# A change to a kernel

A Trainium2 kernel in raw Bass for eight cores. Each change is traced through the code before it is run; then its result is given, and at the end why.

## The inputs

From the reference program:

~~~python
kernel_name = 'mk_seq_postln_d1_jaxref_2048_6a10a5'
~~~

The reference program's inputs, by name, type and shape, before any split over the cores:

~~~text
L0_attn_x: float32 [8, 2048, 2048]
L0_attn_nu_log: float32 [256]
L0_attn_theta_log: float32 [256]
L0_attn_B_re: float32 [256, 2048]
L0_attn_B_im: float32 [256, 2048]
L0_attn_C_re: float32 [2048, 256]
L0_attn_C_im: float32 [2048, 256]
L0_attn_D: float32 [2048]
L0_ffn_norm_w: float32 [2048]
L0_ffn_w_gv: float32 [16384, 2048]
L0_ffn_w_out: float32 [2048, 8192]
~~~

## The kernel

This version passes the check below. Parts that the changes do not touch are left out, as marked.

~~~python
import numpy as np
import ml_dtypes
import concourse.bass as bass
import concourse.mybir as mybir
from concourse.bass_utils import run_bass_kernel_spmd
F32 = mybir.dt.float32
BF16 = mybir.dt.bfloat16
F16 = mybir.dt.float16
F8 = mybir.dt.float8e4
I32 = mybir.dt.int32
AF = mybir.ActivationFunctionType
OP = mybir.AluOpType
AX = mybir.AxisListType
D = 2048
T = 2048
NS = 256
OH = 8192
UN = OH // 128
NC = 4
EPS = 1e-5
QB = 127.0
TWO_PI = 6.283185307179586
RND = 1536.0
OPS = {1: 0, 2: 1, 3: 2, 7: 3, 5: 4, 6: 5, 4: 6}
SEMS = ("vec", "act", "pe", "pool", "d_const", "d_rep", "d_iota", "d_b0", "d_b1", "d_c",
# ... lines 26 to 29 left out
class Count:
    def __init__(self, known):
        self.known, self.at, self.n, self.sem = known, {}, {}, {}
    def did(self, sem, *event):
        self.n[sem] = self.n.get(sem, 0) + 1
        if event:
            self.at[event] = (sem, self.n[sem])
        return self.sem[sem], 1
    def landed(self, sem, *event):
        self.n[sem] = self.n.get(sem, 0) + 16
        if event:
            self.at[event] = (sem, self.n[sem])
        return self.sem[sem], 16
    def when(self, *event):
        sem, value = ("vec", 1) if self.known is None else self.known[event]
        return self.sem[sem], value
    def own(self, sem):
        return self.sem[sem], self.n[sem]
def build_program(known=None):
    nc = bass.Bass("TRN2", target_bir_lowering=False)
    C = Count(known)
    did, landed, when, own = C.did, C.landed, C.when, C.own
    x_h = nc.dram_tensor("x", [T, D], F32, kind="ExternalInput").ap()
    B_h = nc.dram_tensor("B", [128, 16, 512], F32, kind="ExternalInput").ap()
    C_h = nc.dram_tensor("C", [128, 4, D], F32, kind="ExternalInput").ap()
    nul_h = nc.dram_tensor("nul", [128, 2], F32, kind="ExternalInput").ap()
    thl_h = nc.dram_tensor("thl", [128, 2], F32, kind="ExternalInput").ap()
    Dv_h = nc.dram_tensor("Dv", [128, D], F32, kind="ExternalInput").ap()
    nw_h = nc.dram_tensor("nw", [128, D], F32, kind="ExternalInput").ap()
    wg_h = nc.dram_tensor("wg", [4 * UN, 128, 1024], F32, kind="ExternalInput").ap()
    wo_h = nc.dram_tensor("wo", [128, 128, 1024], F32, kind="ExternalInput").ap()
# ... lines 61 to 64 left out
    iota_h = nc.inline_tensor(np.tile(np.arange(1, 513, dtype=np.float32), (128, 1)), "iota").ap()
    x1sp = nc.dram_tensor("x1sp", [16, 128, D], F32, kind="Internal").ap()
    h2sp = nc.dram_tensor("h2sp", [NC, 128, UN, 512], BF16, kind="Internal").ap()
    wca = nc.dram_tensor("wca", [4, 2, 128, 8, 2, 768], F8, kind="Internal").ap()
    wcb = nc.dram_tensor("wcb", [4, 2, 128, 8, 2, 1024], F8, kind="Internal").ap()
    out_h = nc.dram_tensor("out", [T, D], F32, kind="ExternalOutput").ap()
    h2st = h2sp.rearrange("(u h) p j t -> h p u j t", h=2)
    WORDS = 53184
    arena = nc.alloc_sbuf_tensor("arena", [128, WORDS], F32)
    ps = nc.alloc_psum_tensor("ps", [128, 4096], F32)
    def f32(at, n):
        return arena[:, at:at + n]
    def f16(at, n):
        return arena[:, at:at + n // 2].bitcast(F16)
    def b16(at, n):
        return arena[:, at:at + n // 2].bitcast(BF16)
    def f8(at, n):
        return arena[:, at:at + n // 4].bitcast(F8)
    def bank(k):
        return ps[:, k * 512:(k + 1) * 512]
    def pair(k):
        return ps[:, k * 1024:(k + 1) * 1024]
    KB = 52352
    c_id, c_ones, c_idh, c_idb = f32(KB, 128), f32(KB + 128, 128), f16(KB + 256, 128), b16(KB + 320, 128)
    slots = f32(KB + 384, 256)
    def col(k, n=1):
        return arena[:, KB + 640 + k:KB + 640 + k + n]
    nul, thl, pA, pB, mag, gam = col(0, 2), col(2, 2), col(4, 2), col(6, 2), col(8, 2), col(10, 2)
    th, nth, thw, nthw = col(14), col(15), col(16), col(17)
# ... lines 94 to 107 left out
    def car(nh, im):
        return col(84 + nh * 2 + im)
    xT = b16(16384, 8192).rearrange("p (a t) -> p a t", a=16)
    CB = b16(20480, 8192).rearrange("p (s d) -> p s d", s=4)
    XR = [f32(at, 2048) for at in (24576, 26624, 28672, 30720)]
    cosT = [f32(32768 + nh * 1024, 512) for nh in range(2)]
    sinT = [f32(32768 + nh * 1024 + 512, 512) for nh in range(2)]
    H = b16(34816, 2048).rearrange("p (s t) -> p s t", s=4)
    t1, t2, t3, t4 = (f32(35840 + 512 * k, 512) for k in range(4))
    DR, NW, HN = f32(37888, 2048), f32(39936, 2048), f32(41984, 2048)
    iota = HN[:, 0:512]
    Q16 = f16(44032, 2048)
    AB = [f32(45056 + 1024 * k, 1024) for k in range(7)]
    def op_at(o, u):
        return o * 4096 + u * 2048
    def operand(o, u):
        return f16(op_at(o, u), 4096)
    BB = [b16(op_at(3, 1), 4096).rearrange("p (a n) -> p a n", a=8),
          b16(op_at(2, 1), 4096).rearrange("p (a n) -> p a n", a=8)]
    QUAD = {(0, 0): 0, (0, 1): 3, (1, 0): 1, (1, 1): 2}
# ... lines 128 to 130 left out
    RAW = [f32(33280 + 1024 * k, 1024) for k in range(3)]
    SGN = [f16(36352 + 512 * k, 1024) for k in range(2)]
    dqrep = f32(37376, 2048)
    MX, MN = b16(39424, 2048), b16(40448, 2048)
    BS1 = [f32(41472 + 1024 * k, 1024) for k in range(2)]
    BY, BU, BG = (f32(43520 + 1024 * k, 1024) for k in range(3))
    H2 = b16(46592, 2048)
    WRAW = [f32(47616 + 1024 * k, 1024) for k in range(2)]
    QW = [f16(49664 + 512 * k, 1024) for k in range(2)]
    SGW = f16(50688, 1024)
    CMB = [f8(51200 + 448 * k, 1792) for k in range(2)]
    WA = [f8(7168 * k, 12288).rearrange("p (m c o n) -> p m c o n", m=8, c=2, o=3) for k in range(2)]
    WBB = [f8(7168 * k + 3072, 16384).rearrange("p (m c o n) -> p m c o n", m=8, c=2, o=4) for k in range(2)]
    MOVA, MOVB = {1: 0, 2: 1, 6: 2}, {3: 0, 7: 1, 5: 2, 4: 3}
    def xs(b, o):
        return f16(14336 + 7168 * b + 1024 * o, 2048)
    ACC = f32(28672, 8192).rearrange("p (u h d) -> p u h d", u=2, h=2)
    Z = [f32(36864 + 2048 * k, 2048) for k in range(4)]
    TF = [f32(45056, 2048), f32(43008, 2048)]
    HR = [arena[:, 47616 + 1024 * k:47616 + 1024 * (k + 1)] for k in range(3)]
    S2R = [f32(50688 + 512 * k, 512) for k in range(2)]
    DG = f32(51712, 512)
    XO = {1: 0, 2: 1, 7: 2, 4: 3, 5: 4, 6: 5, 3: 6}
    NABS = 4 * UN
    NWA = 128
    def wpos(j, place):
        if j < 22:
            k = j * 6 + place
            return [("sum", k)] if k < NWA else []
        if 23 <= j < 63:
            lo, hi = (j - 23) * NWA // 40, (j - 22) * NWA // 40
            places = (0, 2, 3, 5) if hi - lo == 4 else (0, 2, 5)
            return [("item", lo + places.index(place))] if place in places else []
        return []
    WORDER = [one for j in range(UN) for place in range(6) for one in wpos(j, place)]
    def sync_program(s):
        s.dma_start(out=nul, in_=nul_h[:]).then_inc(*landed("d_const"))
        s.dma_start(out=thl, in_=thl_h[:]).then_inc(*landed("d_const"))
        s.dma_start(out=c_id, in_=id_h[:]).then_inc(*landed("d_const"))
        s.dma_start(out=c_idh, in_=idh_h[:]).then_inc(*landed("d_const"))
        s.dma_start(out=c_idb, in_=idb_h[:]).then_inc(*landed("d_const"))
        s.dma_start(out=c_ones, in_=ones_h[:]).then_inc(*landed("d_const", "const"))
        s.dma_start(out=iota, in_=iota_h[:]).then_inc(*landed("d_iota", "iota"))
        for i in range(4):
            s.dma_start(out=XR[i], in_=x_h[i * 128:(i + 1) * 128, :]).then_inc(*landed(f"d_xa{i}", "x", 0, i))
        s.dma_start(out=DR, in_=Dv_h[:]).then_inc(*landed("d_rep"))
        s.dma_start(out=NW, in_=nw_h[:]).then_inc(*landed("d_rep", "rep"))
        for n in range(NABS):
            if n >= 7:
                s.wait_ge(*when("abs", n - 7))
            s.dma_start(out=AB[n % 7], in_=wg_h[n]).then_inc(*landed(f"d_abs{n % 7}", "ld", n))
        def wgload(n):
            if n < 4 * UN:
                s.dma_start(out=RAW[n % 3], in_=wg_h[n]).then_inc(
                    *landed(f"d_w{n % 3}", "w", n))
        def woload(i):
            if i < len(WORDER):
                kind, k = WORDER[i]
                if i >= 2:
                    s.wait_ge(*when("wused", *WORDER[i - 2]))
                s.dma_start(out=WRAW[i % 2], in_=wo_h[k]).then_inc(
                    *landed(f"d_wo{i % 2}", "wo", kind, k))
        s.wait_ge(*when("H", 3, 1))
        s.wait_ge(*when("mix", 3, 3))
        for n in range(3):
            wgload(n)
        s.wait_ge(*when("abs", NABS - 1))
        for n in range(2, 8):
            s.wait_ge(*when("abs", NABS - n))
        woload(0)
        woload(1)
        i = 2
        for j in range(-1, UN - 1):
            for qd in range(4):
                for place in ((), (0, 1, 2), (3,), (4,))[qd]:
                    if j >= 0 and wpos(j, place):
                        woload(i)
                        i += 1
                s.wait_ge(*when("sg", 4 * (j + 1) + qd))
                wgload(4 * (j + 1) + qd + 3)
            if j >= 0 and wpos(j, 5):
                woload(i)
                i += 1
        def waload(n):
            s.dma_start(out=WA[n % 2].rearrange("p m c o n -> p m (c o n)"),
                        in_=wca[n % 8 // 2, n % 2].rearrange("p m c n -> p m (c n)")).then_inc(
                *landed(f"d_wa{n % 2}", "wa", n))
        def wbload(n):
            s.dma_start(out=WBB[n % 2].rearrange("p m c o n -> p m (c o n)"),
                        in_=wcb[n % 8 // 2, n % 2].rearrange("p m c n -> p m (c n)")).then_inc(
                *landed(f"d_wb{n % 2}", "wb", n))
        def hrload(i):
            m, g = i // 4, i % 4
            c, kq = m // 4, m % 4
            j0 = (32 if g >= 2 else 0) + kq * 8 + (g % 2) * 4
            s.dma_start(out=HR[i % 3].bitcast(BF16), in_=h2sp[c][:, j0:j0 + 4, :].rearrange("p j t -> p (j t)")
                        ).then_inc(*landed(f"d_hr{i % 3}", "hr", i))
        s.wait_ge(*when("wc", NWA - 1))
        s.wait_ge(*when("wc", NWA - 2))
        s.wait_ge(*when("cmb", NWA - 1))
        s.wait_ge(*when("h2st", UN - 2, 0))
        s.wait_ge(*when("h2st", UN - 2, 1))
        for i in range(3):
            hrload(i)
        s.wait_ge(*when("mm", UN - 1, 2))
        waload(0)
        wbload(0)
        s.wait_ge(*when("mm", UN - 1, 3))
        waload(1)
        wbload(1)
        s.wait_ge(*when("h2st", UN - 1, 0))
        s.wait_ge(*when("h2st", UN - 1, 1))
        for i in range(3, 7):
            s.wait_ge(*when("q2", i - 3))
            hrload(i)
        s.wait_ge(*when("am2t", 1))
        for i in range(4):
            s.dma_start(out=Z[i], in_=x1sp[i]).then_inc(*landed(f"d_z{i}", "z1", 0, i))
        for n in range(32):
            c, kq, du = n // 8, n % 8 // 2, n % 2
            if n >= 1 and n + 1 < 32:
                s.wait_ge(*when("om", n - 1, 4))
                wbload(n + 1)
            if n + 2 < 32:
                s.wait_ge(*when("om", n, 2))
                s.wait_ge(*when("om", n, 6))
                waload(n + 2)
            for i in range(7 + n * 2, 9 + n * 2):
                if i < 64:
                    s.wait_ge(*when("q2", i - 3))
                    hrload(i)
        for i in range(4):
            for half in range(2):
                s.wait_ge(*when("fin" if half == 0 else "finb", 3, i))
                s.dma_start(out=out_h[(12 + i) * 128:(13 + i) * 128, half * 1024:(half + 1) * 1024],
                            in_=Z[i][:, half * 1024:(half + 1) * 1024]).then_inc(*landed("d_oh", "oh"))
        for i in range(4):
            s.wait_ge(*when("out", 2, i))
        s.wait_ge(*when("oh"))
    def pool_program(g):
        for k in range(2):
            g.dma_start(out=BB[k], in_=B_h[:, 8 * k:8 * k + 8, :]).then_inc(*landed(f"d_b{k}", "b", k))
        g.dma_start(out=CB, in_=C_h[:]).then_inc(*landed("d_c", "c"))
        g.wait_ge(*when("rep"))
        g.tensor_scalar(DR, DR, 1.0, None, OP.add).then_inc(*did("pool", "dr"))
        for c in range(NC):
            for i in range(4):
                g.wait_ge(*when("xt", c, i, 3))
                g.wait_ge(*own("pool"))
                g.tensor_tensor(XR[i], XR[i], DR, OP.mult).then_inc(*did("pool", "xd", c, i))
            for i in range(4):
                k = c * 4 + i
                g.wait_ge(*when("x1", c, i))
                g.dma_start(out=x1sp[k], in_=XR[i]).then_inc(*landed(f"d_st{i}", "x1st", c, i))
                if k:
                    g.wait_ge(*when("q", (k - 1) // 4, (k - 1) % 4))
                if k == 0:
                    g.wait_ge(*when("trig", 3))
                g.tensor_tensor(HN, XR[i], NW, OP.mult).then_inc(*did("pool", "hn", c, i))
                if c + 1 < NC and i:
                    g.wait_ge(*when("x1st", c, i - 1))
                    g.wait_ge(*when("hn", c, i - 1))
                    r0 = (c + 1) * 512 + (i - 1) * 128
                    g.dma_start(out=XR[i - 1], in_=x_h[r0:r0 + 128, :]).then_inc(
                        *landed(f"d_xb{i - 1}", "x", c + 1, i - 1))
            if c + 1 < NC:
                g.wait_ge(*when("x1st", c, 3))
                g.wait_ge(*own("pool"))
                r0 = (c + 1) * 512 + 3 * 128
                g.dma_start(out=XR[3], in_=x_h[r0:r0 + 128, :]).then_inc(*landed("d_xb3", "x", c + 1, 3))
        def combine(k):
            q11, q12, q21, q22 = (QW[k % 2][:, 256 * i:256 * (i + 1)] for i in range(4))
            y11, y21, t2_, y22, t3_, t1_, t4_ = (CMB[k % 2][:, 256 * i:256 * (i + 1)] for i in range(7))
            g.wait_ge(*when("wadd", k))
            if k >= 2:
                g.wait_ge(*when("wc", k - 2))
            g.tensor_tensor(t1_, q12, q11, OP.subtract, saturate=False).then_inc(*did("pool"))
            g.tensor_copy(y11, q11, saturate=False).then_inc(*did("pool"))
            g.tensor_tensor(t3_, q22, q12, OP.subtract, saturate=False).then_inc(*did("pool"))
            g.wait_ge(*own("pool"))
            g.tensor_tensor(t2_, q22, t1_, OP.subtract, saturate=False).then_inc(*did("pool"))
            g.tensor_copy(y21, q21, saturate=False).then_inc(*did("pool"))
            g.tensor_copy(y22, q22, saturate=False).then_inc(*did("pool"))
            g.wait_ge(*own("pool"))
            g.tensor_tensor(t4_, q21, t2_, OP.subtract, saturate=False).then_inc(*did("pool", "cmb", k))
            g.wait_ge(*own("pool"))
            mm, du, ch = k // 4, k // 2 % 2, k % 2
            g.dma_start(out=wca[mm // 8, du][:, mm % 8, ch, :], in_=CMB[k % 2][:, 0:768]).then_inc(
                *landed(f"d_wc{k % 2}"))
            g.dma_start(out=wcb[mm // 8, du][:, mm % 8, ch, :], in_=CMB[k % 2][:, 768:1792]).then_inc(
                *landed(f"d_wc{k % 2}", "wc", k))
        def h2store(j, h):
            g.wait_ge(*when("h2", j, h))
            g.dma_start(out=h2st[h][:, :, j, :], in_=H2[:, h * 1024:(h + 1) * 1024].rearrange(
                "p (u t) -> p u t", u=2)).then_inc(*landed(f"d_h2{h}", "h2st", j, h))
        def combine_at(j, place):
            for kind, k in wpos(j, place):
                if kind == "item":
                    combine(k)
        for j in range(UN + 1):
            if j:
                combine_at(j - 1, 5)
                h2store(j - 1, 0)
            if j < UN:
                combine_at(j, 0)
            if j:
                h2store(j - 1, 1)
            if j < UN:
                combine_at(j, 2)
                combine_at(j, 3)
        for c in range(NC - 1):
            for i in range(4):
                g.wait_ge(*when("fin", c, i))
                k = c * 4 + i
                g.dma_start(out=out_h[k * 128:(k + 1) * 128, :], in_=Z[i]).then_inc(
                    *landed(f"d_out{i}", "out", c, i))
            for i in range(4):
                g.wait_ge(*when("out", c, i))
                g.dma_start(out=Z[i], in_=x1sp[c * 4 + 4 + i]).then_inc(*landed(f"d_zb{i}", "z1", c + 1, i))
    def act_program(a):
        abs_at = [0]
        def abs_sum(count):
            for n in range(abs_at[0], min(abs_at[0] + count, NABS)):
                a.wait_ge(*when("ld", n))
                a.activation(AB[n % 7], AB[n % 7], AF.Abs, accum_out=slots[:, n:n + 1]).then_inc(
                    *did("act", "abs", n))
            abs_at[0] = min(abs_at[0] + count, NABS)
        def x_evict(c, i, g):
            a.wait_ge(*when("xt", c, i, g))
            if c and i == 0 and g == 0:
                a.wait_ge(*when("bu", c - 1, 3))
            a.activation(xT[:, 4 * g:4 * g + 4, i * 128:(i + 1) * 128],
                         bank(4 + g % 2).rearrange("p (a t) -> p a t", a=4), AF.Copy).then_inc(
                *did("act", "xe", c, i, g))
        def q_evict(c, i, kh):
            u, h = c // 2, c % 2
            a.wait_ge(*when("qt", c, i, kh))
            if c == 3:
                a.wait_ge(*when("bu", 3, 3))
            a.activation(operand(QUAD[kh, h], u).rearrange("p (a t) -> p a t", a=8)[:, :, i * 128:(i + 1) * 128],
                         bank(6 + kh).bitcast(F16).rearrange("p (a t) -> p a t", a=8), AF.Copy,
                         bias=-RND).then_inc(*did("act", "qe", c, i, kh))
        def root(c, i):
            k = i % 2
            a.wait_ge(*when("var", c, i))
            a.activation(sq[k], sq[k], AF.Sqrt).then_inc(*did("act", "root", c, i))
# ... lines 377 to 433 left out
        def sign(j, qd):
            if j >= UN:
                return
            n = 4 * j + qd
            dst = (SX11, SX12, SX21, SX22[j % 2])[qd]
            a.wait_ge(*when("w", n))
            if n == 0:
                a.wait_ge(*when("th"))
                a.wait_ge(*when("hn", 3, 3))
            if qd == 0 and j:
                a.wait_ge(*when("mm", j - 1, 1))
                a.wait_ge(*when("S3", j - 1))
            elif qd == 1 and j:
                a.wait_ge(*when("mm", j - 1, 2))
                a.wait_ge(*when("S4", j - 1))
            elif qd == 2 and j:
                a.wait_ge(*when("mm", j - 1, 7))
            elif qd == 3 and j >= 2:
                a.wait_ge(*when("mm", j - 2, 4))
            a.activation(dst, RAW[n % 3], AF.Sign, bias=nth).then_inc(*did("act"))
            if n >= 2:
                a.wait_ge(*when("qa", n - 2))
            a.activation(SGN[n % 2], RAW[n % 3], AF.Sign, bias=th).then_inc(*did("act", "sg", n))
        def wplace(j, place):
            for kind, k in wpos(j, place):
                raw = WRAW[WORDER.index((kind, k)) % 2]
                a.wait_ge(*when("wo", kind, k))
                if kind == "sum":
# ... lines 462 to 466 left out
                if k >= 2:
                    a.wait_ge(*when("cmb", k - 2))
                a.activation(QW[k % 2], raw, AF.Sign, bias=nthw).then_inc(*did("act"))
                if k:
# ... lines 471 to 474 left out
        for j in range(UN + 1):
            if j < UN:
                a.wait_ge(*when("mm", j, 1))
                if j >= 2:
                    a.wait_ge(*when("h2", j - 2, 0))
# ... lines 480 to 488 left out
            wplace(j, 0)
            a.wait_ge(*when("mm", j, 6))
            if j:
                a.wait_ge(*when("h2", j - 1, 0))
            a.activation(BY, pair(j % 2), AF.Copy).then_inc(*did("act", "y", j))
            wplace(j, 2)
            sign(j + 1, 1)
            a.wait_ge(*when("g11", j))
            a.activation(BS1[j % 2], BS1[j % 2], AF.Silu).then_inc(*did("act", "silu11", j))
            wplace(j, 3)
            sign(j + 1, 2)
            a.wait_ge(*when("mm", j, 5))
            if j:
                a.wait_ge(*when("h2", j - 1, 1))
            a.activation(BU, pair(j % 2), AF.Copy).then_inc(*did("act", "u", j))
            sign(j + 1, 3)
            wplace(j, 5)
        def s2rep(c):
            a.wait_ge(*when("s2mm", c))
            if c >= 2:
                a.wait_ge(*when("hs", (c - 1) * 16 - 1))
            else:
                a.wait_ge(*when("wc", NWA - 1))
                a.wait_ge(*when("wc", NWA - 2))
            a.activation(S2R[c % 2], bank(0) if c == 0 else bank(4), AF.Copy).then_inc(*did("act", "s2r", c))
        def round2(i):
            a.wait_ge(*when("hs", i))
            a.activation(HR[i % 3].bitcast(F16), TF[i % 2 if i < 4 else 0], AF.Copy, bias=RND).then_inc(*did("act", "rd", i))
        def root2(c, i):
            a.wait_ge(*when("var2", c, i))
            a.activation(sq2[i], sq2[i], AF.Sqrt).then_inc(*did("act", "root2", c, i))
        def final(c, i):
            a.wait_ge(*when("nm", c, i))
            z_ = Z[i] if c < 3 else Z[i][:, 0:1024]
            a.activation(z_, z_, AF.Identity, bias=nm2[i], scale=rc2[i]).then_inc(*did("act", "fin", c, i))
        s2rep(0)
        for i in range(4):
            round2(i)
        for n in range(32):
            m, c = n // 2, n // 8
            if n % 8 == 5 and c + 1 < NC:
                s2rep(c + 1)
            if n % 8 == 5 and c:
                for i in range(4):
                    root2(c - 1, i)
            if m + 1 < 16:
                if n % 2 == 0:
                    for i in range(3):
                        round2(4 * (m + 1) + i)
                else:
                    round2(4 * (m + 1) + 3)
            if n % 8 == 5 and c:
                for i in range(4):
                    final(c - 1, i)
        root2(3, 0)
        for i in range(4):
            if i < 3:
                root2(3, i + 1)
            final(3, i)
    def pe_program(t):
        def x_transpose(c, i):
            t.wait_ge(*when("x", c, i))
            for g in range(4):
                n = (c * 4 + i) * 4 + g
                if n >= 2:
                    t.wait_ge(*when("xe", (n - 2) // 16, (n - 2) // 4 % 4, (n - 2) % 4))
                for k in range(4):
                    at = (4 * g + k) * 128
                    r = t.transpose(bank(4 + g % 2)[:, k * 128:(k + 1) * 128], XR[i][:, at:at + 128], c_id)
                r.then_inc(*did("pe", "xt", c, i, g))
        def q_transpose(c, i):
            t.wait_ge(*when("q", c, i))
            k0 = c * 4 + i
            for kh in range(2):
                if k0:
                    t.wait_ge(*when("qe", (k0 - 1) // 4, (k0 - 1) % 4, kh))
                for k in range(8):
                    at = (8 * kh + k) * 128
                    r = t.transpose(bank(6 + kh).bitcast(F16)[:, k * 128:(k + 1) * 128], Q16[:, at:at + 128], c_idh)
                r.then_inc(*did("pe", "qt", c, i, kh))
        def mix(c, i):
            if i == 0:
                t.wait_ge(*when("H", c, 1))
                if c == 0:
                    t.wait_ge(*when("c"))
            else:
                t.wait_ge(*when("z", c, i - 1))
            for dg in range(4):
                for st in range(4):
                    r = t.matmul(bank(dg), H[:, st, i * 128:(i + 1) * 128], CB[:, st, dg * 512:(dg + 1) * 512],
                                 start=(st == 0), stop=(st == 3))
            r.then_inc(*did("pe", "mix", c, i))
# ... lines 581 to 615 left out
        def lhs(j, p):
            return {1: SX11, 2: SX12, 3: SS4[j % 2], 4: SX22[j % 2], 5: SS1, 6: SS2, 7: SX21}[p]
        def gv(j, p):
            dst = pair({1: j % 2, 3: j % 2, 5: j % 2, 6: j % 2, 2: 2, 4: 3, 7: 3}[p])
            for kt in range(8):
                for u in range(2):
                    r = t.matmul(dst[:, u * 512:(u + 1) * 512], lhs(j, p)[:, kt * 128:(kt + 1) * 128],
                                 operand(OPS[p], u)[:, kt * 512:(kt + 1) * 512],
                                 start=(kt == 0 and p in (1, 2, 7)), stop=(kt == 7), skip_group_check=p in (3, 4, 5, 6))
            r.then_inc(*did("pe", "mm", j, p))
        for c in range(NC):
            t.wait_ge(*when("dqr", c))
# ... lines 628 to 667 left out
        def s2mm(c):
            t.wait_ge(*when("diag2", c))
            if c == 0:
                t.wait_ge(*when("g12", UN - 2))
            t.matmul(bank(0) if c == 0 else bank(4), c_ones, DG, start=True, stop=True).then_inc(
                *did("pe", "s2mm", c))
        def om(n, p):
            dst = pair({1: n % 2, 3: n % 2, 5: n % 2, 6: n % 2, 2: 2, 4: 3, 7: 3}[p])
            x_ = xs(n // 2 % 2, XO[p])
            for mm in range(8):
                w_ = WA[n % 2][:, mm, :, MOVA[p], :] if p in MOVA else WBB[n % 2][:, mm, :, MOVB[p], :]
                for u in range(2):
                    r = t.matmul(dst[:, u * 512:(u + 1) * 512].rearrange("p (c n) -> p c n", c=2),
                                 x_[:, (mm * 2 + u) * 128:(mm * 2 + u + 1) * 128], w_,
                                 start=(mm == 0 and p in (1, 2, 7)), stop=(mm == 7),
                                 skip_group_check=p in (3, 4, 5, 6))
            r.then_inc(*did("pe", "om", n, p))
# ... lines 685 to 691 left out
        for n in range(33):
            m = n // 2
            if n < 32:
                t.wait_ge(*when("wa", n))
                t.wait_ge(*when("q2", 4 * m + 1))
                if n == 0:
                    t.wait_ge(*when("s2r", 0))
# ... lines 699 to 709 left out
            if n == 0:
                t.wait_ge(*when("q2", 3))
                om(n, 2)
            t.wait_ge(*when("C2", m, 2))
            t.wait_ge(*when("a11a", n))
            om(n, 6)
            if n:
                t.wait_ge(*when("a11b", n - 1))
                if n % 8 == 5 and n // 8 + 1 < NC:
                    s2mm(n // 8 + 1)
                    t.wait_ge(*when("s2r", n // 8 + 1))
# ... lines 721 to 730 left out
    def vec_program(v):
        def after():
            v.wait_ge(*own("vec"))
        v.wait_ge(*when("p2"))
        v.tensor_scalar(pB, pB, 1.0, None, OP.add).then_inc(*did("vec", "v1"))
        v.wait_ge(*when("p3"))
        v.tensor_scalar(pA, nul, 0.0, None, OP.max).then_inc(*did("vec"))
        after()
        v.tensor_tensor(pA, pA, pB, OP.add).then_inc(*did("vec", "v3"))
        v.wait_ge(*when("p7"))
        v.tensor_scalar(gam, gam, -1.0, 1.0, OP.mult, OP.add).then_inc(*did("vec"))
        after()
        v.tensor_scalar(gam, gam, 0.0, None, OP.max).then_inc(*did("vec", "v5"))
        v.wait_ge(*when("theta"))
        v.wait_ge(*when("iota"))
        v.tensor_scalar(thl, thl, 1.0 / TWO_PI, None, OP.mult).then_inc(*did("vec"))
# ... lines 747 to 753 left out
            v.tensor_copy(t2.bitcast(I32), t1).then_inc(*did("vec"))
# ... lines 755 to 757 left out
            v.tensor_copy(t3, t2.bitcast(I32)).then_inc(*did("vec"))
            after()
            v.tensor_tensor(t1, t1, t3, OP.subtract).then_inc(*did("vec"))
            after()
            v.scalar_tensor_tensor(t3, t1, 0.5, t1, OP.is_gt, OP.subtract).then_inc(*did("vec", "frac", k))
# ... lines 763 to 772 left out
            v.scalar_tensor_tensor(t1, br, g, co, OP.mult, OP.mult).then_inc(*did("vec"))
            v.wait_ge(*when("bu", c, 2 + nh))
            v.scalar_tensor_tensor(t2, bi, g, si, OP.mult, OP.mult).then_inc(*did("vec"))
            v.scalar_tensor_tensor(t3, br, g, si, OP.mult, OP.mult).then_inc(*did("vec"))
            v.scalar_tensor_tensor(t4, bi, g, co, OP.mult, OP.mult).then_inc(*did("vec"))
            after()
            v.tensor_tensor(t1, t1, t2, OP.add).then_inc(*did("vec"))
            v.tensor_tensor(t3, t3, t4, OP.subtract).then_inc(*did("vec"))
            after()
            v.tensor_tensor_scan(t2, a_col, t1, 0.0 if c == 0 else car(nh, 0), OP.mult, OP.add).then_inc(*did("vec"))
            v.tensor_tensor_scan(t4, a_col, t3, 0.0 if c == 0 else car(nh, 1), OP.mult, OP.add).then_inc(*did("vec"))
            after()
            v.tensor_tensor(t1, t2, co, OP.mult).then_inc(*did("vec"))
            v.tensor_tensor(t3, t4, si, OP.mult).then_inc(*did("vec"))
# ... lines 787 to 789 left out
            v.tensor_tensor(H[:, nh, :], t1, t3, OP.add).then_inc(*did("vec"))
            v.tensor_tensor(car(nh, 0), t1[:, 511:512], t3[:, 511:512], OP.add).then_inc(*did("vec"))
            after()
            v.tensor_tensor(t1, t4, co, OP.mult).then_inc(*did("vec"))
            v.tensor_tensor(t3, t2, si, OP.mult).then_inc(*did("vec"))
            after()
            v.tensor_tensor(H[:, 2 + nh, :], t1, t3, OP.subtract).then_inc(*did("vec"))
            v.tensor_tensor(car(nh, 1), t1[:, 511:512], t3[:, 511:512], OP.subtract).then_inc(*did("vec", "H", c, nh))
# ... lines 798 to 801 left out
            v.tensor_tensor(XR[i], XR[i], ps[:, 0:2048], OP.add).then_inc(*did("vec", "z", c, i))
# ... lines 803 to 808 left out
            v.tensor_scalar(sq[k][:, 0:1], mv[k][:, 1:2], EPS, None, OP.add).then_inc(*did("vec"))
# ... lines 810 to 812 left out
        def norm_apply(c, i):
            k = i % 2
            v.wait_ge(*when("root", c, i))
            v.reciprocal(rc[k], sq[k]).then_inc(*did("vec"))
            after()
            v.tensor_tensor(rr[k], sq[k][:, 0:1], rc[k][:, 1:2], OP.mult).then_inc(*did("vec"))
            v.tensor_scalar(XR[i], XR[i], mv[k][:, 0:1], rc[k][:, 0:1], OP.subtract, OP.mult).then_inc(
                *did("vec", "x1", c, i))
# ... lines 821 to 825 left out
            v.tensor_reduce(mabs[k], HN, AX.X, OP.max, apply_absolute_value=True).then_inc(*did("vec"))
            after()
            v.tensor_scalar(a_i, mabs[k], rr[k], 1e-5, OP.mult, OP.max).then_inc(*did("vec"))
# ... lines 829 to 831 left out
            v.tensor_scalar(sc[k], tmpc[k], rr[k], QB, OP.mult, OP.mult).then_inc(*did("vec"))
# ... lines 833 to 835 left out
            v.tensor_scalar(Q16, HN, sc[k], RND, OP.mult, OP.add).then_inc(*did("vec", "q", c, i))
# ... lines 837 to 863 left out
            v.tensor_tensor(T1, Y12, Y11, OP.subtract).then_inc(*did("vec"))
            after()
            v.tensor_tensor(T2, Y22, T1, OP.subtract).then_inc(*did("vec"))
            v.tensor_tensor(Y12, Y22, Y12, OP.subtract).then_inc(*did("vec"))
            after()
            v.tensor_tensor(T4, Y21, T2, OP.subtract).then_inc(*did("vec", "T4"))
# ... lines 870 to 872 left out
        v.tensor_scalar(th, bank(7)[:, 0:1], 1.0 / (D * 2.0 * OH), 1e-5, OP.mult, OP.max).then_inc(*did("vec"))
        after()
        v.tensor_scalar(nth, th, -0.5, None, OP.mult).then_inc(*did("vec"))
        after()
        v.tensor_scalar(th, th, 0.5, None, OP.mult).then_inc(*did("vec", "th"))
        after()
        def qadd(j, qd):
            if j >= UN:
                return
            n = 4 * j + qd
            dst = (SX11, SX12, SX21, SX22[j % 2])[qd]
            v.wait_ge(*when("sg", n))
            v.tensor_tensor(dst, dst, SGN[n % 2], OP.add).then_inc(*did("vec", "qa", n))
        def combos(j):
            after()
            if j:
                v.wait_ge(*when("mm", j - 1, 5))
            v.tensor_tensor(SS1, SX21, SX22[j % 2], OP.add).then_inc(*did("vec", "S1", j))
            after()
            if j:
                v.wait_ge(*when("mm", j - 1, 6))
            v.tensor_tensor(SS2, SS1, SX11, OP.subtract).then_inc(*did("vec", "S2", j))
            v.tensor_tensor(SX21, SX11, SX21, OP.subtract).then_inc(*did("vec", "S3", j))
            after()
            if j >= 2:
                v.wait_ge(*when("mm", j - 2, 3))
            v.tensor_tensor(SS4[j % 2], SX12, SS2, OP.subtract).then_inc(*did("vec", "S4", j))
        def wadd(j, place):
            for kind, k in wpos(j, place):
                if kind == "item":
                    v.wait_ge(*when("wused", kind, k))
                    v.tensor_tensor(QW[k % 2], QW[k % 2], SGW, OP.add).then_inc(*did("vec", "wadd", k))
        def wabs(j, place):
            for kind, k in wpos(j, place):
                if kind == "sum":
                    v.wait_ge(*when("wo", kind, k))
                    v.tensor_reduce(slots[:, k:k + 1], WRAW[WORDER.index((kind, k)) % 2], AX.X, OP.add,
                                    apply_absolute_value=True).then_inc(*did("vec", "wused", kind, k))
        def largest(lo, hi, part):
            after()
            v.tensor_tensor(MX[:, lo:hi], MX[:, lo:hi], H2[:, lo:hi], OP.max).then_inc(*did("vec"))
            v.tensor_tensor(MN[:, lo:hi], MN[:, lo:hi], H2[:, lo:hi], OP.min).then_inc(*did("vec"))
            after()
            v.tensor_scalar(MN[:, lo:hi], MN[:, lo:hi], -1.0, None, OP.mult).then_inc(*did("vec"))
            after()
            v.tensor_tensor(MX[:, lo:hi], MX[:, lo:hi], MN[:, lo:hi], OP.max).then_inc(*did("vec", "mx2", part))
        qadd(0, 0)
        v.wait_ge(*when("dqr", 3))
        v.tensor_scalar(dqrep, dqrep, th, 1.0 / QB, OP.mult, OP.mult).then_inc(*did("vec"))
        v.tensor_scalar(dqv, am, th, 1.0 / QB, OP.mult, OP.mult).then_inc(*did("vec", "dqv"))
        qadd(0, 1)
        qadd(0, 2)
        for j in range(UN + 1):
            if j:
                v.wait_ge(*when("mm", j - 1, 7))
                v.wait_ge(*when("u", j - 1))
                v.tensor_tensor(BU, BU, pair(3), OP.add).then_inc(*did("vec", "c22", j - 1))
# ... lines 930 to 932 left out
            if j:
                wadd(j - 1, 5)
                v.wait_ge(*when("mm", j - 1, 3))
                after()
                v.tensor_tensor(BG, pair((j - 1) % 2), dqrep[:, 1024:2048], OP.mult).then_inc(*did("vec", "g12", j - 1))
                v.wait_ge(*when("mm", j - 1, 4))
                v.wait_ge(*when("y", j - 1))
                v.tensor_tensor(BY, BY, pair(3), OP.add).then_inc(*did("vec", "c21", j - 1))
# ... lines 941 to 944 left out
                v.tensor_tensor(H2[:, 0:1024], BY, BS1[(j - 1) % 2], OP.mult).then_inc(*did("vec", "h2", j - 1, 0))
# ... lines 946 to 954 left out
                v.tensor_tensor(H2[:, 1024:2048], BU, BG, OP.mult).then_inc(*did("vec", "h2", j - 1, 1))
            if j == UN:
                break
            qadd(j + 1, 0)
            v.wait_ge(*when("mm", j, 2))
            v.wait_ge(*when("s1", j))
            v.tensor_tensor(BS1[j % 2], BS1[j % 2], pair(2), OP.add).then_inc(*did("vec", "c11", j))
            after()
            v.tensor_tensor(BS1[j % 2], BS1[j % 2], dqrep[:, 0:1024], OP.mult).then_inc(*did("vec", "g11", j))
            if j == 22:
                v.wait_ge(*when("wused", "sum", NWA - 1))
                v.wait_ge(*when("wused", "sum", NWA - 2))
                v.reduce_sum(wtot, slots[:, 0:NWA], axis=AX.X).then_inc(*did("vec", "osum"))
                v.wait_ge(*when("otot"))
                v.tensor_scalar(thw, pair(3)[:, 0:1], 1.0 / (D * float(OH)), 1e-5, OP.mult, OP.max).then_inc(
                    *did("vec"))
                after()
                v.tensor_scalar(nthw, thw, -0.5, None, OP.mult).then_inc(*did("vec"))
                after()
                v.tensor_scalar(thw, thw, 0.5, None, OP.mult).then_inc(*did("vec", "thw"))
# ... lines 975 to 978 left out
                v.tensor_tensor(MX, MX if j > 1 else H2, H2, OP.max).then_inc(*did("vec"))
# ... lines 980 to 983 left out
                after()
                v.tensor_tensor(MN, MN if j > 1 else H2, H2, OP.min).then_inc(*did("vec", "mxn", j - 1))
        def scales2(part):
            tiles = [(4, 0, 0)] if part == 0 else [(6, 0, 2), (6, 4, 1), (7, 0, 3)]
            v.wait_ge(*when("mxt", part))
            for where, k, c in tiles:
                v.tensor_reduce(s2c[:, c * 4:c * 4 + 4],
                                bank(where).bitcast(BF16).rearrange("p (k t) -> p k t", k=8)[:, k:k + 4, :],
                                AX.X, OP.max).then_inc(*did("vec", "am2t", part))
            lo, hi = (0, 4) if part == 0 else (4, 16)
            s_, d_, q_ = s2c[:, lo:hi], dq2[:, lo:hi], dqv[:, lo:hi]
            after()
            v.tensor_tensor(d_, s_, q_, OP.mult).then_inc(*did("vec"))
            after()
            v.tensor_scalar(d_, d_, 1e-5, None, OP.max).then_inc(*did("vec"))
            after()
            v.reciprocal(s_, d_).then_inc(*did("vec"))
            after()
            v.tensor_tensor(s_, s_, q_, OP.mult).then_inc(*did("vec"))
            after()
            v.tensor_scalar(s_, s_, QB, None, OP.mult).then_inc(*did("vec"))
            v.tensor_scalar(d_, d_, thw, 0.5 / QB, OP.mult, OP.mult).then_inc(*did("vec"))
        def diag2(c):
            if c:
                v.wait_ge(*when("s2mm", c - 1))
            after()
            for i in range(4):
                n = c * 4 + i
                v.tensor_scalar(DG[:, i * 128:(i + 1) * 128], c_id, s2c[:, n:n + 1], None, OP.mult).then_inc(
                    *did("vec", "diag2", c))
        def scale2(i):
            m = i // 4
            v.wait_ge(*when("hr", i))
            if i == 0:
                v.wait_ge(*when("h2st", UN - 1, 0))
                v.wait_ge(*when("h2st", UN - 1, 1))
            if i % 16 == 0:
                v.wait_ge(*when("s2r", m // 4))
            if i >= 4:
                v.wait_ge(*when("rd", i - 1))
            elif i >= 2:
                v.wait_ge(*when("rd", i - 2))
            tf = TF[i % 2 if i < 4 else 0]
            for half in range(2):
                src = HR[i % 3].bitcast(BF16).rearrange("p (j t) -> p j t", j=4)[:, 2 * half:2 * half + 2, :]
                rep = S2R[m // 4 % 2].rearrange("p (o t) -> p o t", o=1).broadcast_to([128, 2, 512])
                v.tensor_tensor(tf[:, half * 1024:(half + 1) * 1024].rearrange("p (j t) -> p j t", j=2), src, rep,
                                OP.mult).then_inc(*did("vec", "hs", i))
        def whole2(i):
            m, g = i // 4, i % 4
            kh, mm = g // 2, (g % 2) * 4
            v.wait_ge(*when("rd", i))
            if m >= 2:
                v.wait_ge(*when("om", 2 * (m - 2) + 1, 4))
            elif m == 0 and g == 0:
                v.wait_ge(*when("mm", UN - 1, 4))
            for h in range(2):
                src = HR[i % 3].bitcast(F16).rearrange("p (j u h t) -> p j u h t", j=4, u=2, h=2)[:, :, :, h, :]
                dst = xs(m % 2, 2 * h + kh).rearrange("p (j u t) -> p j u t", j=8, u=2)[:, mm:mm + 4, :, :]
                v.tensor_scalar(dst, src, -RND, None, OP.add).then_inc(*did("vec", "q2", i))
        def combos2(m, first):
            X11, X12, X21, X22, S1, S2, S4 = (xs(m % 2, o) for o in range(7))
            after()
            if first:
                v.tensor_tensor(S1, X21, X22, OP.add).then_inc(*did("vec", "C2", m, 1))
                after()
                v.tensor_tensor(S2, S1, X11, OP.subtract).then_inc(*did("vec", "C2", m, 2))
            else:
                v.tensor_tensor(S4, X12, S2, OP.subtract).then_inc(*did("vec", "C2", m, 3))
                v.tensor_tensor(X21, X11, X21, OP.subtract).then_inc(*did("vec", "C2", m, 4))
        def acc(n, h, dh):
            at = (n % 2) * 1024 + dh * 512
            return ACC[:, :, h, at:at + 512]
        def take(n, p, bankpair, h, dh, name, first):
            src = pair(bankpair).rearrange("p (u d) -> p u d", u=2)
            v.wait_ge(*when("om", n, p))
            after()
            if first:
                v.tensor_copy(acc(n, h, dh), src).then_inc(*did("vec", name, n))
            else:
                v.tensor_tensor(acc(n, h, dh), acc(n, h, dh), src, OP.add).then_inc(*did("vec", name, n))
        stat2 = [slots[:, 24 * i:24 * i + 24] for i in range(4)]
        def residual(c, du, i):
            n = c * 4 + i
            z_ = Z[i][:, du * 1024:(du + 1) * 1024]
            v.wait_ge(*when("z1", c, i))
            v.scalar_tensor_tensor(z_, ACC[:, i // 2, i % 2, du * 1024:(du + 1) * 1024], dq2[:, n:n + 1], z_,
                                   OP.mult, OP.add).then_inc(*did("vec", "res", c, du))
        def half_stats(i, du):
            for g in range(2 * du, 2 * du + 2):
                v.bn_stats(stat2[i][:, 6 * g:6 * g + 6], Z[i][:, 512 * g:512 * (g + 1)]).then_inc(*did("vec"))
        def last_var(c, i):
            after()
            v.bn_aggr(mv2[i], stat2[i]).then_inc(*did("vec"))
            after()
            v.tensor_scalar(sq2[i], mv2[i][:, 1:2], EPS / 4, None, OP.add).then_inc(*did("vec", "var2", c, i))
        def last_stats(c, i):
            after()
            if i == 0 and c:
                v.wait_ge(*when("fin", c - 1, 3))
            half_stats(i, 0)
            half_stats(i, 1)
            last_var(c, i)
        def last_cols(c, i):
            v.wait_ge(*when("root2", c, i))
            v.reciprocal(rc2[i], sq2[i]).then_inc(*did("vec"))
            after()
            v.scalar_tensor_tensor(nm2[i], mv2[i][:, 0:1], -1.0, rc2[i], OP.mult, OP.mult).then_inc(
                *did("vec", "nm", c, i))
# ... lines 1093 to 1107 left out
        for n in range(33):
# ... lines 1109 to 1134 left out
                if even:
                    whole2(4 * m + 4)
                    scale2(4 * m + 5)
                else:
                    whole2(4 * m + 7)
            if n % 8 == 7:
                after()
                residual(c, 0, 0)
                residual(c, 0, 2)
            if n:
                take(n, 6, n % 2, 1, 0, "a21a", f1)
            if more:
                if even:
                    whole2(4 * m + 5)
                    scale2(4 * m + 6)
                else:
                    combos2(m + 1, True)
            if n % 8 == 7:
                residual(c, 0, 1)
                residual(c, 0, 3)
            if n % 8 == 0 and c:
                residual(c - 1, 1, 0)
                residual(c - 1, 1, 2)
            if 1 <= n % 8 <= 4 and c:
                last_stats(c - 1, n % 8 - 1)
            if n % 8 == 5 and c:
                for i in range(4):
                    last_cols(c - 1, i)
            take(n, 2, 2, 0, 0, "a11b", False)
            if more and not even:
                combos2(m + 1, False)
            if n % 8 == 0 and c:
                residual(c - 1, 1, 1)
                residual(c - 1, 1, 3)
            if n == 31:
                after()
                v.wait_ge(*when("fin", 2, 3))
                for i in range(4):
                    half_stats(i, 0)
            if n % 8 == 4 and c + 1 < NC:
                diag2(c + 1)
        def last_apply(i):
            z_ = Z[i][:, 1024:2048]
            after()
            v.tensor_scalar(z_, z_, rc2[i], nm2[i], OP.mult, OP.add).then_inc(*did("vec", "finb", 3, i))
        for i in range(4):
            after()
            residual(3, 1, i)
            after()
            half_stats(i, 1)
            last_var(3, i)
            if i:
                last_cols(3, i - 1)
                last_apply(i - 1)
        last_cols(3, 3)
        last_apply(3)
    held = [nc.semaphore(name) for name in SEMS]
# ... lines 1192 to 1199 left out
    for one in reversed(held):
        one.__exit__(None, None, None)
    return nc, C.at
_CACHE = {}
def kernel(L0_attn_x, L0_attn_nu_log, L0_attn_theta_log, L0_attn_B_re,
# ... lines 1205 to 1207 left out
    BATCH = x.shape[0]
# ... lines 1209 to 1229 left out
    for bb in range(BATCH):
        out[bb] = np.asarray(res.results[bb]["out"])
    return out
~~~

## The check

Each version is built for the chip and then run in the instruction-level simulator with its race detector on. The run must end, and the outputs must be finite and agree with the reference within bounds. A version can fail by a data race, a semaphore race, a deadlock, NaN or inf, wrong values, a read of memory that it has not written, or a refusal by the build. The simulator fills memory that was never written with NaN and refuses most reads of bytes that still belong to an earlier tile.

## Change 1, to the kernel above

~~~diff
--- before.py
+++ after.py
@@ -163,6 +163,10 @@
             return [("item", lo + places.index(place))] if place in places else []
         return []
     WORDER = [one for j in range(UN) for place in range(6) for one in wpos(j, place)]
+    def hidden(i):
+        m, g = i // 4, i % 4
+        j0 = (32 if g >= 2 else 0) + m % 4 * 8 + (g % 2) * 4
+        return h2sp[m // 4][:, j0:j0 + 4, :].rearrange("p j t -> p (j t)")
     def sync_program(s):
         s.dma_start(out=nul, in_=nul_h[:]).then_inc(*landed("d_const"))
         s.dma_start(out=thl, in_=thl_h[:]).then_inc(*landed("d_const"))
@@ -190,6 +194,17 @@
                     s.wait_ge(*when("wused", *WORDER[i - 2]))
                 s.dma_start(out=WRAW[i % 2], in_=wo_h[k]).then_inc(
                     *landed(f"d_wo{i % 2}", "wo", kind, k))
+        def wcstore(k):
+            mm, du, ch = k // 4, k // 2 % 2, k % 2
+            s.wait_ge(*when("cmb", k))
+            s.dma_start(out=wca[mm // 8, du][:, mm % 8, ch, :], in_=CMB[k % 2][:, 0:768]).then_inc(
+                *landed(f"d_wc{k % 2}"))
+            s.dma_start(out=wcb[mm // 8, du][:, mm % 8, ch, :], in_=CMB[k % 2][:, 768:1792]).then_inc(
+                *landed(f"d_wc{k % 2}", "wc", k))
+        def wopiece(i):
+            woload(i)
+            if i < len(WORDER) and WORDER[i][0] == "item" and WORDER[i][1] >= 4:
+                wcstore(WORDER[i][1] - 4)
         s.wait_ge(*when("H", 3, 1))
         s.wait_ge(*when("mix", 3, 3))
         for n in range(3):
@@ -204,12 +219,12 @@
             for qd in range(4):
                 for place in ((), (0, 1, 2), (3,), (4,))[qd]:
                     if j >= 0 and wpos(j, place):
-                        woload(i)
+                        wopiece(i)
                         i += 1
                 s.wait_ge(*when("sg", 4 * (j + 1) + qd))
                 wgload(4 * (j + 1) + qd + 3)
             if j >= 0 and wpos(j, 5):
-                woload(i)
+                wopiece(i)
                 i += 1
         def waload(n):
             s.dma_start(out=WA[n % 2].rearrange("p m c o n -> p m (c o n)"),
@@ -220,14 +235,11 @@
                         in_=wcb[n % 8 // 2, n % 2].rearrange("p m c n -> p m (c n)")).then_inc(
                 *landed(f"d_wb{n % 2}", "wb", n))
         def hrload(i):
-            m, g = i // 4, i % 4
-            c, kq = m // 4, m % 4
-            j0 = (32 if g >= 2 else 0) + kq * 8 + (g % 2) * 4
-            s.dma_start(out=HR[i % 3].bitcast(BF16), in_=h2sp[c][:, j0:j0 + 4, :].rearrange("p j t -> p (j t)")
-                        ).then_inc(*landed(f"d_hr{i % 3}", "hr", i))
+            s.dma_start(out=HR[i % 3].bitcast(BF16), in_=hidden(i)).then_inc(*landed(f"d_hr{i % 3}", "hr", i))
+        for k in range(NWA - 4, NWA):
+            wcstore(k)
         s.wait_ge(*when("wc", NWA - 1))
         s.wait_ge(*when("wc", NWA - 2))
-        s.wait_ge(*when("cmb", NWA - 1))
         s.wait_ge(*when("h2st", UN - 2, 0))
         s.wait_ge(*when("h2st", UN - 2, 1))
         for i in range(3):
@@ -240,9 +252,6 @@
         wbload(1)
         s.wait_ge(*when("h2st", UN - 1, 0))
         s.wait_ge(*when("h2st", UN - 1, 1))
-        for i in range(3, 7):
-            s.wait_ge(*when("q2", i - 3))
-            hrload(i)
         s.wait_ge(*when("am2t", 1))
         for i in range(4):
             s.dma_start(out=Z[i], in_=x1sp[i]).then_inc(*landed(f"d_z{i}", "z1", 0, i))
@@ -255,10 +264,6 @@
                 s.wait_ge(*when("om", n, 2))
                 s.wait_ge(*when("om", n, 6))
                 waload(n + 2)
-            for i in range(7 + n * 2, 9 + n * 2):
-                if i < 64:
-                    s.wait_ge(*when("q2", i - 3))
-                    hrload(i)
         for i in range(4):
             for half in range(2):
                 s.wait_ge(*when("fin" if half == 0 else "finb", 3, i))
@@ -314,11 +319,6 @@
             g.wait_ge(*own("pool"))
             g.tensor_tensor(t4_, q21, t2_, OP.subtract, saturate=False).then_inc(*did("pool", "cmb", k))
             g.wait_ge(*own("pool"))
-            mm, du, ch = k // 4, k // 2 % 2, k % 2
-            g.dma_start(out=wca[mm // 8, du][:, mm % 8, ch, :], in_=CMB[k % 2][:, 0:768]).then_inc(
-                *landed(f"d_wc{k % 2}"))
-            g.dma_start(out=wcb[mm // 8, du][:, mm % 8, ch, :], in_=CMB[k % 2][:, 768:1792]).then_inc(
-                *landed(f"d_wc{k % 2}", "wc", k))
         def h2store(j, h):
             g.wait_ge(*when("h2", j, h))
             g.dma_start(out=h2st[h][:, :, j, :], in_=H2[:, h * 1024:(h + 1) * 1024].rearrange(
@@ -339,14 +339,16 @@
                 combine_at(j, 2)
                 combine_at(j, 3)
         for c in range(NC - 1):
-            for i in range(4):
-                g.wait_ge(*when("fin", c, i))
-                k = c * 4 + i
-                g.dma_start(out=out_h[k * 128:(k + 1) * 128, :], in_=Z[i]).then_inc(
-                    *landed(f"d_out{i}", "out", c, i))
-            for i in range(4):
-                g.wait_ge(*when("out", c, i))
-                g.dma_start(out=Z[i], in_=x1sp[c * 4 + 4 + i]).then_inc(*landed(f"d_zb{i}", "z1", c + 1, i))
+            for i in range(5):
+                if i < 4:
+                    g.wait_ge(*when("fin", c, i))
+                    k = c * 4 + i
+                    g.dma_start(out=out_h[k * 128:(k + 1) * 128, :], in_=Z[i]).then_inc(
+                        *landed(f"d_out{i}", "out", c, i))
+                if i:
+                    g.wait_ge(*when("out", c, i - 1))
+                    g.dma_start(out=Z[i - 1], in_=x1sp[c * 4 + 3 + i]).then_inc(
+                        *landed(f"d_zb{i - 1}", "z1", c + 1, i - 1))
     def act_program(a):
         abs_at = [0]
         def abs_sum(count):
@@ -514,6 +516,10 @@
         def round2(i):
             a.wait_ge(*when("hs", i))
             a.activation(HR[i % 3].bitcast(F16), TF[i % 2 if i < 4 else 0], AF.Copy, bias=RND).then_inc(*did("act", "rd", i))
+            if i and i + 2 < 64:
+                a.wait_ge(*when("q2", i - 1))
+                a.dma_start(out=HR[(i + 2) % 3].bitcast(BF16), in_=hidden(i + 2)).then_inc(
+                    *landed(f"d_hr{(i + 2) % 3}", "hr", i + 2))
         def root2(c, i):
             a.wait_ge(*when("var2", c, i))
             a.activation(sq2[i], sq2[i], AF.Sqrt).then_inc(*did("act", "root2", c, i))
@@ -528,18 +534,16 @@
             m, c = n // 2, n // 8
             if n % 8 == 5 and c + 1 < NC:
                 s2rep(c + 1)
-            if n % 8 == 5 and c:
-                for i in range(4):
-                    root2(c - 1, i)
+            if 2 <= n % 8 <= 5 and c:
+                root2(c - 1, n % 8 - 2)
             if m + 1 < 16:
                 if n % 2 == 0:
                     for i in range(3):
                         round2(4 * (m + 1) + i)
                 else:
                     round2(4 * (m + 1) + 3)
-            if n % 8 == 5 and c:
-                for i in range(4):
-                    final(c - 1, i)
+            if 2 <= n % 8 <= 5 and c:
+                final(c - 1, n % 8 - 2)
         root2(3, 0)
         for i in range(4):
             if i < 3:
@@ -1157,9 +1161,8 @@
                 residual(c - 1, 1, 2)
             if 1 <= n % 8 <= 4 and c:
                 last_stats(c - 1, n % 8 - 1)
-            if n % 8 == 5 and c:
-                for i in range(4):
-                    last_cols(c - 1, i)
+            if 2 <= n % 8 <= 5 and c:
+                last_cols(c - 1, n % 8 - 2)
             take(n, 2, 2, 0, 0, "a11b", False)
             if more and not even:
                 combos2(m + 1, False)
~~~

### Trace

1. The diff, in order.
   - `hidden(i)`: the DRAM slice of h2sp that a hidden load reads.
   - `wcstore`, `wopiece`: the wca/wcb stores from CMB move from the Pool queue to the sync queue, semaphores d_wc0/1.
   - The loop calls `wopiece`; after it come stores 124..127; `wait cmb 127` goes.
   - Sync keeps hidden loads 0..2 only; loads 3..63 and their q2 waits go.
   - Pool loses its stores, and its Z store/reload loop is staggered (d_out, d_zb).
   - `round2(i)` issues load i+2 into HR[(i+2)%3] on the Act queue, d_hr.
   - `root2`, `final` and `last_cols` spread over n%8 = 2..5.

2. Does a store read CMB before it is complete? `wcstore(k)` waits `cmb k`, the last Pool increment of `combine(k)`. That value counts every earlier Pool increment, so all seven pieces are done. `combine(k)` still waits `wc k-2` before overwriting CMB[k%2]. Each parity receives 32 per k, and store k+2 needs cmb k+2, which needs wc k. No two values can be confused. The DMAs keep float8 on both sides, so nothing casts on the hardware queue.

3. Can the new wait in sync close a cycle? Loading item k waits `wused` of the item two back, k-2. For Act, item k-2 begins with `cmb k-4`, so the following `wcstore(k-4)` hardly adds a wait. First trip: loading item 4 stores 0, after cmb 0, and combine 2 then gets wc 0. Middle: combine(k-4) needs wc k-6, stored two pieces earlier.

4. The last trip, j=62, has items 124..127 at places 0, 2, 3, 5. Sync at place 0 loads 126 and stores 122; at place 2 it loads 127 and stores 123. Combine 124 needs wc 122 and combine 125 needs wc 123, so Act's items 126 and 127 proceed. Combine 126 needs wc 124, stored after sg 255. `sign(63,3)` stands before `wplace(62,5)`, and no printed wait on that path needs combine 126: `h2store(61,1)` comes ahead of it on Pool. Stores 124, 125, 126, 127 then alternate with combines 126 and 127. Lines of `wplace` and some calls of `sign` are left out; the printed ones show no cycle.

5. The removed `wait cmb 127` is contained in `wcstore(127)`. HR covers words 47616..50688, over WRAW and QW; loads 0..2 come after wc 127 and 126, so no reader of those bytes remains.

6. Act's loads: at i=1 it loads 3 into HR[0] after q2 0; i=2 loads 4 into HR[1] after q2 1; i=61 loads 63 into HR[0] after q2 60. q2 is the second of whole2's two increments, and `whole2` waits `rd`, so both the vector reads and Act's rewrite of the slot are finished.

7. Is the DRAM source ready, now that Act never waits for h2st 63? q2 0 follows `scale2(0)`, which waits `h2st` 63 on both halves. Those totals cover all earlier h2 stores. The chain orders load 3 and the later ones.

8. Does Act's wait on q2 i-1 after `rd i` block the vector engine? `whole2(i-1)` needs rd i-1, already given, and om of two rows back. The printed steady order is whole2 then the next scale2, for example whole2(4m+4), scale2(4m+5), so q2 i-1 precedes hs i there. The opening order is in left-out lines; the rd values up to i are given before Act blocks.

9. d_hr now takes increments from two queues: the first 16 from sync, later ones from Act. Load 3 is issued after scale2(0) consumed value 16, so increments of one slot never overlap. The counts are right if sync is traced before Act; that assembly is left out, though the definitions stand in that order. The Trainium skill's page on DMA says two DMAs in flight on one semaphore can satisfy a wait early; here they are not in flight together.

10. The staggered norm: `last_stats(c-1,k)` is at n%8=k+1; root2, last_cols and final for k are at k+2. Act's root2 precedes its rounds and waits only the preceding vector trip; last_cols follows the trip's printed scale2 calls; final waits nm after Act's rounds. For n=10: var2 from n=9, root2, rounds 24..26, nm, fin. For n=13, s2rep(2) stays ahead of root2(0,3). No cycle appears. `fin c-2,3` still guards reuse of the columns.

11. Pool's i=4 trip reloads Z[3] from x1sp[c*4+7], the same tile as before. Each reload waits `out` for its slot. Reads of Z[0] by the vector end before var2, hence before fin.

12. The removed q2 0..3 waits also stood before sync's `s.dma_start(out=Z[i], in_=x1sp[i])`. What did they order? Z[3] is words 43008..45056, and `TF = [f32(45056, 2048), f32(43008, 2048)]` makes TF[1] exactly those words. scale2(1) and scale2(3) write TF[1]; round2(1) and round2(3) read it. The old q2 3 implied rd 3. Now, of the waits before the Z loads, only `s.wait_ge(*when("am2t", 1))` could imply it.

13. Does am2t 1 imply rd 3? It is an increment of the vector engine in `scales2(1)`. If that call follows whole2(3), or scale2(4), which waits rd 3, the chain holds. If it stands between diag2(0) and scale2(0), the Z[3] load meets TF[1] in use: a data race. The call is in the left-out lines after `last_cols`, so the printed lines do not decide it. Part 1's scales are for rows 1..3, first used by diag2(1) at n=4, and the shared banks 6 and 7 are not needed until om writes pair 3. A late place is natural; an early one, filling the wait for s2r 0, is possible.

14. Other Z regions: MX and MN, in Z[1] and Z[2], are protected by am2t 1 as before, since the transposes precede it.

15. Weighing: stores, combines, loads and norm columns close on printed waits. The riskiest new access is the Z[3] load over TF[1], closed by the am2t 1 wait only if scales2(1) follows rd 3 on the vector engine. If it does not, the first fault would be a data race; the shared d_hr is a smaller risk. The forecast is a pass by a modest margin.

Verdict before the run: it passes the check (chance of passing: 60 in 100).

### Result

The version failed with a data race.

~~~text
RaceCondition: Single-core race (core 0)
WRITE(arena) without proper synchronization with prior op READ(arena) that updates d_wc1 to 2032, but this WRITE only waited on d_wc1 >= 2016. The prior op is SDMA packets on HWDGE queue of SP (qSPDynamicHW) engines 0,1,2,3,4,5,6,7,8,9,10,11,12,13,14,15 (#1035 on engine 0).
Prior Instruction I-1977 :  SP DMACopy out=[dt.float8e4@wca_set+11021568:[[12288, 128], [1, 768]]] in=[dt.float8e4@arena_set+206592:[[212736, 128], [1, 768]]] queue=qSPDynamicHW mode=Copy oob_is_err=True cce_op=AluOpType.bypass single_packet=False ant_dge_precooked=True  update:S[d_wc1]+=16
Current Instruction I-25423 : DVE TensorScalarPtr out=[dt.float32@arena_set+51712:[[53184, 128], [1, 128]]] in=[dt.float32@arena_set+52352:[[53184, 128], [1, 128]], dt.float32@arena_set+53042:[[53184, 128], [1, 1]]] op0=AluOpType.mult reverse0=False op1=AluOpType.bypass reverse1=False apply_transpose=False is_tensor_scalar_addr=False is_scalar_tensor_tensor=False is_tensor_tensor_scan=False negate_second_output=False  update:S[vec]++1
~~~

## Trying a fix

The prior op's own increment takes d_wc1 to 2032; the DVE write waited only for 2016. Each odd k adds 32, so `wc 125` is 2016 and 2032 is the wca store of k=127, still reading `CMB[1][:, 0:768]`, words 51648 to 51840. The write is `diag2(0)` into DG from word 51712, inside them. Before the change these stores were on the Pool queue ahead of the last h2 stores; likely the vector engine's order came through those, since a later write in one ring follows an earlier read. `wcstore` put them on the SP queue, where that order is lost. `diag2(0)` has to wait for `wc 127`; later calls inherit it, and CMB[0] ends below DG. Likewise, dropping sync's q2 waits left TF[1] under Z[3] on left-out order, so `rd 3` is added there.

~~~diff
--- before.py
+++ after.py
@@ -254,4 +254,5 @@
         s.wait_ge(*when("h2st", UN - 1, 1))
         s.wait_ge(*when("am2t", 1))
+        s.wait_ge(*when("rd", 3))
         for i in range(4):
             s.dma_start(out=Z[i], in_=x1sp[i]).then_inc(*landed(f"d_z{i}", "z1", 0, i))
@@ -1011,4 +1012,6 @@
             if c:
                 v.wait_ge(*when("s2mm", c - 1))
+            else:
+                v.wait_ge(*when("wc", NWA - 1))
             after()
             for i in range(4):
~~~

The final d_wc1 count, 2048, covers both stores of k=127 before DG is written. Sync issues them after `cmb 127`, which needs only earlier vector work, so the wait closes no cycle. `rd 3` needs hidden loads 0 to 3 and nothing that sync issues after it. Neither wait changes a count. What remains is another order formerly carried by the Pool ring, or a fault in left-out lines; a pass is clearly more likely. Chance of passing: 83 in 100.

The patched version passed the check.

The run confirms the `wc` 127 wait as the cure, with no overlap of DG with these stores; the patched version was not run on a chip. The `rd` 3 wait guesses at left-out order, may be more than needed, and was not tested alone. The forecast's "which needs only earlier vector work" is false: `cmb` 127 also needs Act's sign pass, sync's load and `wc` 125.

## Why change 1 failed

The deciding rule is in the Trainium skill's page on DMA: in one engine's queue, a later descriptor that has finished shows that the earlier ones have finished reading, and across queues only the completion semaphore orders. Before the change Pool issued the store of k = 127 ahead of `h2store(62, 0)`, and reuse of H2 for row 63 likely waited for that later DMA; the lines that would hold this wait are left out. A chip could otherwise store float32 bytes of DG as weights (not run).

The trace in hindsight. Step 5 is true of the words it names, but its scope was too narrow. It noted that "HR covers words 47616..50688, over WRAW and QW" and that "no reader of those bytes remains", but it did not ask what later overlays CMB itself, the buffer that the moved DMAs read. DG and `S2R = [f32(50688 + 512 * k, 512) for k in range(2)]` are printed beside it. `s2rep` waits wc for c = 0 and 1; `diag2(0)` had only `after()`, the vector engine's own count.

Steps 2 to 4 followed CMB reuse only between combines; their counts hold. Step 15 was false in saying that stores "close on printed waits": no printed wait put the DG write of `diag2(0)` after the stores of k = 127. It also called the Z[3] load the riskiest access. The reported race was elsewhere, and since the patched version adds `rd` 3 before those loads, its pass does not show whether the doubt of steps 12 and 13 was real. Step 9's shared d_hr is kept in the patched version, which passed.

To carry over. When DMAs that read a buffer move to another issuing queue, list every later tile that overlays that buffer's words and check that each first writer is still ordered after those DMAs' reads, by a wait for their full completion count or by another chain that holds on the new queue, since order implied by later DMAs on the old queue is lost.
